# A change to a kernel

A Trainium2 kernel in raw Bass. Each change is traced through the code before it is run; then its result is given, and at the end why.

## The inputs

From the reference program:

~~~python
kernel_name = 'mk_gnn_preln_d4_gnn_r16_e0aee0'
~~~

The reference program's inputs, by name, type and shape:

~~~text
x: float32 [6250, 16]
src: int32 [206250]
dst: int32 [206250]
edge_attr_16: float32 [206250, 16]
edge_attr_6: float32 [206250, 6]
L0_gnn_W_gcn: float32 [16, 48]
L0_gnn_W1: float32 [48, 32]
L0_gnn_b1: float32 [32]
L0_gnn_W2: float32 [32, 16]
L0_gnn_b2: float32 [16]
L1_gnn_W1: float32 [6, 64]
L1_gnn_b1: float32 [64]
L1_gnn_W2: float32 [64, 256]
L1_gnn_b2: float32 [256]
L1_gnn_bias: float32 [16]
L1_gnn_gamma: float32 [16]
L1_gnn_beta: float32 [16]
L2_gnn_W1: float32 [64, 32]
L2_gnn_b1: float32 [64]
L2_gnn_W2: float32 [16, 64]
L2_gnn_b2: float32 [16]
L3_gnn_W_msg: float32 [16, 256]
L3_gnn_b_msg: float32 [256]
L3_gnn_W_attn: float32 [16, 256]
L3_gnn_b_attn: float32 [256]
~~~

## The kernel

This version passes the check below. Parts that the changes do not touch are left out, as marked.

~~~python
from contextlib import ExitStack
import concourse.bass as bass
from concourse import mybir
from concourse.alu_op_type import AluOpType as ALU
F32 = mybir.dt.float32
BF16 = mybir.dt.bfloat16
F16 = mybir.dt.float16
I32 = mybir.dt.int32
ACT = mybir.ActivationFunctionType
AX = mybir.AxisListType
P = 128
N = 6250
C = -(-N // P)
NP = C * P
E = 206250
L = -(-E // P)
D = 16
J = 26
NB = L // J
J3 = 13
NB3 = L // J3
T2 = 18
# ... lines 23 to 27 left out
NC = 7
NBLK = 8
GW = 4
NPIECE = 3
GP = 3
JP = J - GP * GW
assert NB * J == L and NB % 2 == 0 and NB3 * J3 == L and NB3 % 2 == 0
class Chain:
    def __init__(self, eng, sem):
        self.eng, self.sem, self.n, self.base = eng, sem, 0, 0
    def do(self, ins):
        ins.then_inc(self.sem, 1)
        self.n += 1
        return self.n
    def wait(self, n):
        self.eng.wait_ge(self.sem, self.base + n)
    def sync(self):
        self.eng.wait_ge(self.sem, self.base + self.n)
    def to(self, ins):
        self.do(ins)
        self.sync()
    def tell(self, sem):
        self.sync()
        self.eng.sem_inc(sem, 1)
    def loop(self, i, per):
        self.start, self.per, self.base = self.n, per, i * per
    def end(self, turns):
        assert self.n - self.start == self.per, (self.n - self.start, self.per)
        self.n, self.base = self.start + turns * self.per, 0
def gnn_kernel(nc, a, out):
# ... lines 58 to 60 left out
    def ps(name, shape, c, dt=F32):
        return c.enter_context(nc.psum_tensor(name, shape, dt))
    def sem(name, c=ctx):
# ... lines 64 to 70 stand in the diff
    run_max = dram("run_max", (P * L, S3 // 3))
    run_den = dram("run_den", (P * L, S3 // 3))
    run_num = dram("run_num", (P * L, S3 // 3))
    merged = dram("merged", (NP, T2))
    src_key = dram("src_key", (L, P), F16)
    src_blk8 = dram("src_blk8", (L, P), F16)
    with ctx:
        ident = sb("ident", [P, P])
# ... lines 79 to 84 left out
        agg = sb("agg", [P, C, D])
        tmp = sb("tmp", [P, C, D])
# ... lines 87 to 101 left out
        through = sb("through", [P, P])
# ... lines 103 to 105 left out
        srci = sb("srci", [P, L], I32)
        pieces = sb("pieces", [P, NPIECE, NC * NBLK, D], BF16)
        key_of = sb("key_of", [P, NC])
        blk_of = sb("blk_of", [P, 1])
        pick = sb("pick", [P, D])
# ... lines 111 to 132 left out
                def _(e):
                    for s in used:
                        e.sem_clear(s)
            sems.close()
            used.clear()
        def block_cols(i, b):
            return bass.ds(i * (2 * J) + b * J, J)
# ... lines 140 to 150 left out
            def of(self, per, more):
                return self.k * per + more if self.i is None else self.i * (2 * per) + (self.k * per + more)
            def half(self, per, more):
                return self.k // 2 * per + more if self.i is None else self.i * per + (self.k // 2 * per + more)
            def cols(self, size=J, more=0):
                return bass.ds(self.of(size, more), size)
            def plus(self, d):
                return At(self.k + d, self.i)
        def walk(e, n, step, ch=None, per=0, head=0, tail=2):
# ... lines 160 to 170 left out
        def bank_free(k, banks, per):
            last = k - banks if k >= banks else max(q for q in range(per) if q % banks == k) - per
            return last + 1 + banks
        c, sbl, psl, seml = stage("prep")
        with c:
# ... lines 176 to 201 left out
            with nc.Block() as block:
# ... lines 203 to 325 left out
                def _(e):
# ... lines 327 to 333 left out
                    e.wait_ge(s_mm, NB + 2)
                    e.sem_inc(s_cnt, 1)
# ... lines 336 to 341 left out
                def _(e):
                    e.wait_ge(s_deg, 2)
                    e.activation(dinv[:, :], v1[:, :], ACT.Sqrt).then_inc(s_sqrt, 1)
# ... lines 345 to 357 stand in the diff
                        ch.to(e.tensor_tensor(h[:, :, :], tmp[:, :, :], tmp[:, :, :], ALU.mult))
                        ch.to(e.tensor_reduce(v2[:, :], h[:, :, :], AX.X, ALU.add))
                        ch.tell(s_var)
                        e.wait_ge(s_std, 1)
                        ch.to(e.reciprocal(v1[:, :], v1[:, :]))
                        ch.to(e.tensor_tensor(tmp[:, :, :], tmp[:, :, :], bc_f(v1), ALU.mult))
# ... lines 364 to 384 stand in the diff
                            e.wait_ge(s_row, 1)
                            for q in range(C):
                                e.indirect_dma_start(out=starts, out_offset=indices(first_edge, q), in_=row[:, q, :],
                                                     in_offset=None, bounds_check=P * L - 1,
                                                     oob_is_err=False).then_inc(s_begin, 16)
                            e.wait_ge(s_tab, 16)
                            e.indirect_dma_start(out=at_run[:, :], out_offset=None, in_=tab[2],
                                                 in_offset=indices(first_node, 0)).then_inc(s_at, 16)
                            e.wait_ge(s_begin, 16 * C)
                            e.wait_ge(s_at, 16)
                            e.indirect_dma_start(out=starts, out_offset=indices(run_start, 0), in_=at_run[:, :],
                                                 in_offset=None, bounds_check=P * L - 1,
                                                 oob_is_err=False).then_inc(s_at, 16)
# ... lines 398 to 403 stand in the diff
        s_turns = sem("turns")
        def turn_wait(e, s, value):
            e.wait_ge(s, value)
            e.sem_inc(s_turns, 1)
        def indices(idx, b):
            return bass.IndirectOffsetOnAxis(ap=idx[:, b:b + 1], axis=0)
        def scan_block(e, ch, cols, msg, run, before):
            for f in range(D):
                ch.do(e.tensor_tensor_scan(run[:, :, f], same[:, cols], msg[:, :, f], before[:, J - 1, f:f + 1],
                                           ALU.mult, ALU.add))
        def node_sums(k, last):
            c, sbl, psl, seml = stage(f"sums{k}")
# ... lines 416 to 426 left out
                    def _(e):
                        e.transpose(pa[0:D, 0:P], last, ident[:, :]).then_inc(s_t, 1)
                        e.wait_ge(s_sh, 1)
                        e.transpose(pb[:, 0:D], shifted[:, :], ident[0:D, 0:D]).then_inc(s_back, 1)
# ... lines 431 to 455 left out
                    def _(e):
                        e.wait_ge(s_cd, 16)
                        e.dma_start(more[:, :, :], by_node(corr[k])).then_inc(s_more, 16)
        norm_and_table(0)
        c, sbl, psl, seml = stage("gcn")
        with c:
# ... lines 462 to 477 left out
                seml(f"{n}0", f"{n}1") for n in ("rows", "got", "run", "st", "kept"))
            run_rows = runs[0].rearrange("(p l) f -> p l f", p=P)
            with nc.Block() as block:
                @block.sync
                def _(e):
                    def load_rows(at):
                        cols = bass.ds(at.of(J, JP), J - JP)
                        for t, rows in ((key, src_key), (blk, src_blk8)):
                            e.dma_start(t[at.b].rearrange("p g n -> p (g n)"),
                                        rows[cols, :].rearrange("l n -> (l n)")[None, :].to_broadcast([P, (J - JP) * P])
                                        ).then_inc(s_rows[at.b], 16)
# ... lines 489 to 512 left out
                def _(e):
# ... lines 514 to 518 left out
                    def chosen(at, g):
                        q = (at.b * GP + g) % 2
                        if g == 0:
                            e.wait_ge(s_rows[at.b], at.half(32, 32))
                        e.wait_ge(s_acc, at.of(GP, g + 1))
                        for n in range(NC):
                            hit = e.tensor_scalar(hot[q][:, n, :], key[at.b][:, g, :], key_of[:, n:n + 1], None, ALU.is_equal)
                        hit.then_inc(s_hot, 1)
                    def mask(at, g):
                        q = (at.b * GP + g) % 2
                        e.wait_ge(s_acc, at.of(GP, g + 3))
                        e.wait_ge(s_sel, at.of(GP, g + 1))
                        e.scalar_tensor_tensor(out=held[q][:, :], in0=blk[at.b][:, g, :], scalar=blk_of[:, 0:1],
                                               in1=pacc[q][:, :], op0=ALU.is_equal, op1=ALU.mult).then_inc(s_mask, 1)
# ... lines 533 to 557 stand in the diff
                    ch.do(e.tensor_scalar(v2[:, :], v2[:, :], 1e-5, None, ALU.max))
                    ch.tell(s_deg)
# ... lines 560 to 562 left out
                def _(e):
                    e.wait_ge(s_clear, 1)
                    e.sem_inc(s_mm, 2)
                    e.sem_inc(s_acc, 2)
                    e.sem_inc(s_sel, 2)
                    def summed(at, g):
                        q = (at.b * GP + g) % 2
                        turn_wait(e, s_hot, at.of(GP, g + 1))
# ... lines 571 to 577 left out
                        mm.then_inc(s_acc, 1)
                    def picked(at, g):
                        q = (at.b * GP + g) % 2
                        turn_wait(e, s_mask, at.of(GP, g + 3))
                        turn_wait(e, s_moved, at.of(GP, g + 1))
                        for j in range(GW):
                            mm = e.matmul(psel[q][:, j * D:(j + 1) * D], held[q][:, j * P:(j + 1) * P], pick[:, :],
                                          start=True, stop=True)
                        mm.then_inc(s_sel, 1)
                    def counted(at):
# ... lines 588 to 607 stand in the diff
                    def moved(at, g):
                        q = (at.b * GP + g) % 2
                        if g == 0 and at.k >= 2:
                            e.wait_ge(s_run[at.b], at.half(1, 0))
                        e.wait_ge(s_sel, at.of(GP, g + 3))
                        e.copy(got[at.b][:, JP + g * GW:JP + (g + 1) * GW, :].rearrange("p j f -> p (j f)"),
                               psel[q][:, 0:GW * D]).then_inc(s_moved, 1)
                    def low_digits(at, j0, j1):
                        for j in range(j0, j1):
                            if j == 0:
                                e.wait_ge(s_lo, at.of(1, 0))
                            e.activation(apart2[:, j, :], iota_f[:, :], ACT.Square, scale=-1.0,
                                         bias=src_lo[:, bass.ds(at.of(J, j), 1)]).then_inc(s_sq, 1)
                        if j1 == J:
                            e.wait_ge(s_sq, at.of(J, J))
                            e.wait_ge(s_mm, at.of(1, 1))
# ... lines 624 to 634 stand in the diff
                    e.activation(dis[:, :], v2[:, :], ACT.Sqrt).then_inc(s_sqrt, 1)
            banks.close()
            node_sums(0, run[1][:, J - 1, :])
        c, sbl, psl, seml = stage("gcn_nodes")
        with c:
            G = 7
            Wg, W1, b1 = sbl("Wg", [D, 48]), sbl("W1", [48, 32]), sbl("b1", [32, 1])
            W2 = sbl("W2", [33, D])
            part = [sbl(f"part{b}", [P, G, D]) for b in range(2)]
            aT, fT, uT = sbl("aT", [D, G * P]), sbl("fT", [48, G * P]), sbl("uT", [33, G * P])
            pt, pf, pu = ([psl(f"{n}{q}") for q in range(2)] for n in "tfu")
            po = psl("o")
            s_w, s_v, s_part, s_t, s_at, s_f, s_ft, s_u, s_ut, s_o, s_free = seml(
                "w", "v", "part", "t", "at", "f", "ft", "u", "ut", "o", "free")
            split = ((0, 4), (4, 7))
            with nc.Block() as block:
                @block.sync
                def _(e):
                    for t, n in ((Wg[:, :], "L0_gnn_W_gcn"), (W1[:, :], "L0_gnn_W1"),
                                 (b1[:, :], "L0_gnn_b1"), (W2[0:32, :], "L0_gnn_W2"), (W2[32:33, :], "L0_gnn_b2")):
                        e.dma_start(t, a[n]).then_inc(s_w, 16)
# ... lines 656 to 681 left out
                def _(e):
                    e.wait_ge(s_w, 80)
                    with e.Fori(0, C // G) as i:
# ... lines 685 to 698 left out
                        for g in range(G):
                            mm = e.matmul(po[:, g * D:(g + 1) * D], uT[:, g * P:(g + 1) * P], W2[:, :],
                                          start=True, stop=True)
                        mm.then_inc(s_o, 1)
                @block.scalar
                def _(e):
                    e.wait_ge(s_w, 80)
                    with e.Fori(0, C // G) as i:
                        for q, (lo, hi) in enumerate(split):
                            e.wait_ge(s_u, i * 2 + (q + 1))
                            e.activation(uT[0:32, lo * P:hi * P], pu[q][0:32, 0:(hi - lo) * P], ACT.Relu,
                                         bias=b1[:, 0:1]).then_inc(s_ut, 1)
        renew_semaphores()
# ... lines 712 to 848 stand in the diff
        with c:
            bias, gamma, beta = (sbl(n, [P, D]) for n in ("bias", "gamma", "beta"))
            part, mean, std = (sbl(n, [P, D]) for n in ("part", "mean", "std"))
            pm, pv = psl("m"), psl("v")
            s_w, s_v, s_p, s_m, s_std = seml("w", "v", "p", "m", "std")
            def bc_n(t):
                return t[:, None, :].to_broadcast([P, C, D])
            with nc.Block() as block:
                @block.sync
                def _(e):
                    for t, n in ((bias, "bias"), (gamma, "gamma"), (beta, "beta")):
                        e.dma_start(t[:, :], a[f"L1_gnn_{n}"].to_broadcast([P, D])).then_inc(s_w, 16)
                @block.tensor
                def _(e):
                    for k, t in enumerate((pm, pv)):
                        e.wait_ge(s_p, k + 1)
                        e.matmul(t[:, 0:D], ones[:, :], part[:, :], start=True, stop=True).then_inc(s_m, 1)
                @block.scalar
                def _(e):
                    e.wait_ge(s_m, 2)
                    e.activation(std[:, :], pv[:, 0:D], ACT.Sqrt, bias=eps[:, 0:1], scale=1.0 / N).then_inc(s_std, 1)
# ... lines 870 to 896 left out
        c, sbl, psl, seml = stage("sheaf")
        H2 = 64
        JH = J // 2
        NW = 4
        with c:
# ... lines 902 to 928 left out
                seml(f"{n}0", f"{n}1") for n in ("idx", "begun", "got_a", "got_b", "run", "st", "kept"))
# ... lines 930 to 934 left out
            JA = 2 * parts[0][1]
# ... lines 936 to 997 left out
                    def hidden(at, g):
                        q = (at.b * NG + g) % 2
                        turn_wait(e, s_gTc, at.of(NG, g + 3))
                        turn_wait(e, s_zc, at.of(NG, g + 1))
                        e.matmul(pz[q][:, 0:2 * P], Wz[:, :], gT[q][:, :], start=True, stop=True).then_inc(s_z, 1)
# ... lines 1003 to 1129 left out
                    def high_digits(at, half):
                        hi = src_hi[:, bass.ds(at.of(J, half * JH), JH)]
                        ch.do(e.tensor_tensor(hot_hi[half][:, :, :], iota_f[:, None, 0:C].to_broadcast([P, JH, C]),
                                              hi[:, :, None].to_broadcast([P, JH, C]), ALU.is_equal))
# ... lines 1134 to 1230 left out
        c, sbl, psl, seml = stage("attn")
        CH = D * D
        TAKES = {"act": (1, 3, 5), "dve": (0, 2, 4, 6, 7, 8, 9, 10, 11, 12)}
        BANKS = {"act": 1, "dve": 3}
# ... lines 1235 to 1237 left out
        with c:
# ... lines 1239 to 1255 left out
            s_idx, s_ef, s_got, s_sc = (seml(f"{n}0", f"{n}1") for n in ("idx", "ef", "got", "sc"))
# ... lines 1257 to 1294 left out
                    def gather(at):
                        turn_wait(e, s_idx[at.b], at.half(16, 16))
                        for j in range(J3):
                            e.indirect_dma_start(out=got[at.b][:, j, :], out_offset=None, in_=tab[3],
                                                 in_offset=indices(idx[at.b], j)).then_inc(s_got[at.b], 16)
# ... lines 1300 to 1453 left out
            G = 7
# ... lines 1455 to 1463 left out
            with nc.Block() as block:
# ... lines 1465 to 1489 left out
                def _(e):
                    e.wait_ge(s_put, 16)
                    e.dma_start(more[:, :, :], by_node(merged)).then_inc(s_more, 16)
                    e.wait_ge(s_more, 16)
# ... lines 1494 to 1502 left out
                def _(e):
# ... lines 1504 to 1550 left out
                    for k in range(C // G):
# ... lines 1552 to 1557 left out
                        e.sem_inc(s_done, 1)
# ... lines 1559 to 1563 left out
                    ch.to(e.tensor_tensor(x[:, :, :], x[:, :, :], agg[:, :, :], ALU.add))
        c, sbl, psl, seml = stage("store")
        s_out, = seml("out")
        with nc.Block() as block:
            @block.sync
# ... lines 1569 to 1575 stand in the diff
def kernel(**inputs):
    import numpy as np
    import concourse.bacc as bacc
    from concourse.bass_utils import run_bass_kernel_spmd
    got = {k: np.asarray(v) for k, v in inputs.items()}
# ... lines 1581 to 1584 left out
    src = np.concatenate([got["src"], np.full(pad, NP - 1, np.int32)])
    dst = np.concatenate([[-1], got["dst"], np.full(pad, NP - 1), [-1]]).astype(np.int32)
    nodes = np.concatenate([got["x"], np.zeros((NP - N, D), np.float32)])
    arrays = {
        "x": np.ascontiguousarray(nodes.reshape(C, P, D).transpose(1, 0, 2)),
        "src": src.reshape(P, L),
        "srcT": np.ascontiguousarray(src.reshape(P, L).T).reshape(P, L),
        "dst": np.stack([dst[p * L:p * L + L + 2] for p in range(P)]),
        "ef16": edges(got["edge_attr_16"]),
        "ef6": edges(got["edge_attr_6"]),
# ... lines 1595 to 1600 stand in the diff
    nc = bacc.Bacc("TRN2", target_bir_lowering=False, num_devices=1)
    a = {k: nc.dram_tensor(f"in_{k}", v.shape, mybir.dt.from_np(v.dtype), kind="ExternalInput").ap()
         for k, v in arrays.items()}
# ... lines 1604 to 1608 left out
~~~

## The check

Each version is built for the chip and then run in the instruction-level simulator with its race detector on. The run must end, and the outputs must be finite and agree with the reference within bounds. A version can fail by a data race, a semaphore race, a deadlock, NaN or inf, wrong values, a read of memory that it has not written, or a refusal by the build. The simulator fills memory that was never written with NaN and refuses most reads of bytes that still belong to an earlier tile. The race detector takes semaphore waits and drains, with what follows from them, as order. Queue order serves between TensorE's matmuls and transposes, except in the row-tile case below; on another engine it does not order a compute instruction's write after an earlier compute instruction's read, whatever the distance. It also counts as data races, when nothing orders them, two engines on one PSUM bank and 32-partition quadrant, reads included; two matmuls from different row tiles of one tiling mode into one bank and quadrant; and two Pool instructions in which different Q7 cores both read or both write the same 16 partitions, the cores being counted from each operand's start partition. A wait on an engine's compute instruction covers its earlier compute instructions. Most reads of SBUF or PSUM bytes last written under another tensor's name are refused, padding included.

## Change 1, to the kernel above

~~~diff
--- before.py
+++ after.py
@@ -64,7 +64,7 @@
         return c.enter_context(nc.semaphore(name))
     def dram(name, shape, dt=F32):
         return nc.dram_tensor(name, shape, dt, kind="Internal").ap()
-    tab = [dram(f"tab{k}", (NP, T2 if k == 2 else D)) for k in range(4)]
+    tab = [dram(f"tab{k}", (NP, (D, 2 * D, T2, D)[k])) for k in range(4)]
     runs = [dram(f"runs{k}", (P * L, D)) for k in range(3)]
     corr = [dram(f"corr{k}", (NP, D)) for k in range(3)]
     starts = dram("starts", (P * L, T2))
@@ -345,13 +345,22 @@
         def norm_and_table(k):
             c, sbl, psl, seml = stage(f"norm{k}")
             with c:
-                row = sbl("row", [P, C, T2]) if k == 2 else tmp if k == 0 else h
+                row = sbl("row", [P, C, T2 if k == 2 else 2 * D]) if k in (1, 2) else tmp if k == 0 else h
                 s_v, s_var, s_std, s_row, s_tab, s_begin, s_at = seml("v", "var", "std", "row", "tab", "begin", "at")
                 at_run = sbl("at_run", [P, T2])
+                if k == 1:
+                    NT = -(-C // NBLK)
+                    wide_b2 = sbl("wide_b2", [P, NBLK, D])
+                    hT = sbl("hT", [P, NT, P])
+                    pT, pB = [psl(f"turn{q}") for q in range(2)], [psl(f"times{q}") for q in range(2)]
+                    s_w, s_zero, s_h, s_t, s_hT, s_b = seml("w", "zero", "h", "t", "hT", "b")
                 with nc.Block() as block:
                     @block.vector
                     def _(e):
                         ch = Chain(e, s_v)
+                        if k == 1:
+                            ch.do(e.memset(wide_b2[:, :, :], 0.0))
+                            ch.tell(s_zero)
                         ch.to(e.tensor_reduce(v1[:, :], x[:, :, :], AX.X, ALU.add))
                         ch.to(e.tensor_scalar(v1[:, :], v1[:, :], 1.0 / D, None, ALU.mult))
                         ch.to(e.tensor_tensor(tmp[:, :, :], x[:, :, :], bc_f(v1), ALU.subtract))
@@ -364,21 +373,62 @@
                         ch.to(e.tensor_scalar(h[:, :, :], tmp[:, :, :], 0.0, None, ALU.max))
                         if k == 0:
                             ch.do(e.tensor_tensor(row[:, :, :], h[:, :, :], bc_f(dinv), ALU.mult))
+                        if k == 1:
+                            e.sem_inc(s_h, 1)
+                            ch.do(e.tensor_copy(row[:, :, 0:D], h[:, :, :]))
                         if k == 2:
                             ch.do(e.tensor_copy(row[:, :, 0:D], h[:, :, :]))
                             ch.do(e.tensor_copy(row[:, :, D:D + 1], dis[:, :, None]))
                             ch.do(e.memset(row[:, :, D + 1:T2], 1.0))
-                        ch.tell(s_row)
-                        if k == 0:
-                            ch.to(e.tensor_copy(pieces[:, 0, 0:C, :], row[:, :, :]))
-                            ch.to(e.tensor_tensor(agg[:, :, :], row[:, :, :], pieces[:, 0, 0:C, :], ALU.subtract))
+                        if k != 1:
+                            ch.tell(s_row)
+                        if k in (0, 1):
+                            whole = row if k == 0 else h
+                            ch.to(e.tensor_copy(pieces[:, 0, 0:C, :], whole[:, :, :]))
+                            ch.to(e.tensor_tensor(agg[:, :, :], whole[:, :, :], pieces[:, 0, 0:C, :], ALU.subtract))
                             ch.to(e.tensor_copy(pieces[:, 1, 0:C, :], agg[:, :, :]))
                             ch.to(e.tensor_tensor(agg[:, :, :], agg[:, :, :], pieces[:, 1, 0:C, :], ALU.subtract))
                             ch.to(e.tensor_copy(pieces[:, 2, 0:C, :], agg[:, :, :]))
+                        if k == 1:
+                            for q in range(2):
+                                e.wait_ge(s_b, q + 1)
+                                n0, n1 = q * 4 * NBLK, min(C, (q + 1) * 4 * NBLK)
+                                ch.do(e.tensor_copy(row[:, n0:n1, D:], pB[q][:, 0:(n1 - n0) * D].rearrange(
+                                    "p (c f) -> p c f", f=D)))
+                            ch.tell(s_row)
                     @block.scalar
                     def _(e):
                         e.wait_ge(s_var, 1)
                         e.activation(v1[:, :], v2[:, :], ACT.Sqrt, bias=eps[:, 0:1], scale=1.0 / D).then_inc(s_std, 1)
+                        if k == 1:
+                            for q in range(2):
+                                e.wait_ge(s_t, q + 1)
+                                n0, n1 = q * 4, min(NT, (q + 1) * 4)
+                                rest = (C - (n1 - 1) * NBLK) * D
+                                if rest < P:
+                                    n1 -= 1
+                                    e.copy(hT[0:rest, n1, :], pT[q][0:rest, n1 % 4 * P:(n1 % 4 + 1) * P]).then_inc(s_hT, 1)
+                                e.copy(hT[:, n0:n1, :].rearrange("p n m -> p (n m)"),
+                                       pT[q][:, 0:(n1 - n0) * P]).then_inc(s_hT, 1)
+                    if k == 1:
+                        @block.tensor
+                        def _(e):
+                            e.wait_ge(s_h, 1)
+                            for q in range(2):
+                                for n in range(q * 4, min(NT, (q + 1) * 4)):
+                                    n0, n1 = n * NBLK, min(C, (n + 1) * NBLK)
+                                    mm = e.transpose(pT[q][0:(n1 - n0) * D, n % 4 * P:(n % 4 + 1) * P],
+                                                     h[:, n0:n1, :].rearrange("p c f -> p (c f)"), ident[:, :])
+                                mm.then_inc(s_t, 1)
+                            e.wait_ge(s_w, 16 * NBLK)
+                            for q in range(2):
+                                e.wait_ge(s_hT, 2 * q + 1)
+                                for n in range(q * 4, min(NT, (q + 1) * 4)):
+                                    c = min(C, (n + 1) * NBLK) - n * NBLK
+                                    mm = e.matmul(pB[q][:, n % 4 * P:n % 4 * P + c * D], hT[0:c * D, n, :],
+                                                  wide_b2[0:c * D, 0:c, :].rearrange("p b f -> p (b f)"),
+                                                  start=True, stop=True)
+                                mm.then_inc(s_b, 1)
                     if k == 2:
                         @block.gpsimd
                         def _(e):
@@ -398,6 +448,11 @@
                             e.wait_ge(s_at, 32)
                     @block.sync
                     def _(e):
+                        if k == 1:
+                            e.wait_ge(s_zero, 1)
+                            for b in range(NBLK):
+                                e.dma_start(wide_b2[b * D:(b + 1) * D, b, :],
+                                            a["L1_gnn_b2"].rearrange("k (i o) -> (k i) o", i=D)).then_inc(s_w, 16)
                         e.wait_ge(s_row, 1)
                         e.dma_start(by_node(tab[k]), row[:, :, :]).then_inc(s_tab, 16)
                         e.wait_ge(s_tab, 16)
@@ -533,25 +588,28 @@
                     def high_digits(at):
                         e.wait_ge(s_mm, at.of(1, 1))
                         one_hot(e, digits[at.b][:, :, P:], src_hi, at.cols(), C).then_inc(s_hi, 1)
-                    def by_matmul(at, between=()):
-                        for g in range(GP + 1):
-                            if g < GP:
-                                chosen(at, g)
-                            for make in between[g:g + 1]:
-                                make()
-                            if g >= 1:
-                                mask(at, g - 1)
+                    def ahead(at, g):
+                        mask(at, g)
+                        nxt, g = (at, g + 2) if g + 2 < GP else (at.plus(1), g + 2 - GP)
+                        if nxt.k < NB:
+                            chosen(nxt, g)
                     def step(at):
-                        if at.k < NB - 1:
-                            by_matmul(at.plus(1), [lambda: high_digits(at)])
-                        else:
-                            high_digits(at)
+                        more = at.k < NB - 1
+                        if more:
+                            for g in range(GP - 1):
+                                ahead(at.plus(1), g)
                         e.wait_ge(s_got[at.b], at.half(16 * JP, 16 * JP))
                         e.wait_ge(s_moved, at.of(GP, GP + 2))
                         e.wait_ge(s_kept[at.b], at.half(1, 1))
                         scan_block(e, ch, at.cols(), got[at.b], run[at.b], run[1 - at.b])
                         ch.tell(s_run[at.b])
-                    by_matmul(At(0))
+                        if more:
+                            ahead(at.plus(1), GP - 1)
+                        high_digits(at)
+                    for g in range(2):
+                        chosen(At(0), g)
+                    for g in range(GP):
+                        ahead(At(0), g)
                     walk(e, NB, step, ch, D)
                     e.wait_ge(s_mm, NB + 2)
                     ch.to(e.tensor_tensor(v2[:, :], cnt_d[:, :], pcnt[:, 0:C], ALU.add))
@@ -588,20 +646,23 @@
                         turn_wait(e, s_hi, at.of(1, 1))
                         turn_wait(e, s_lo, at.of(1, 1))
                         count(e, pcnt, digits[at.b]).then_inc(s_mm, 1)
-                    def by_matmul(at):
-                        summed(at, 0)
-                        for g in range(1, GP):
-                            summed(at, g)
-                            picked(at, g - 1)
                     def step(at):
+                        nxt = at.plus(1)
                         if at.k < NB - 1:
-                            by_matmul(at.plus(1))
-                        counted(at)
+                            summed(nxt, 0)
+                        picked(at, GP - 1)
                         if at.k < NB - 1:
-                            picked(at.plus(1), GP - 1)
-                    by_matmul(At(0))
-                    picked(At(0), GP - 1)
-                    walk(e, NB, step)
+                            for g in range(1, GP):
+                                summed(nxt, g)
+                                picked(nxt, g - 1)
+                        if at.k > 0:
+                            counted(at.plus(-1))
+                    summed(At(0), 0)
+                    for g in range(1, GP):
+                        summed(At(0), g)
+                        picked(At(0), g - 1)
+                    walk(e, NB, step, head=2)
+                    counted(At(NB - 1))
                 @block.scalar
                 def _(e):
                     e.sem_inc(s_moved, 2)
@@ -624,11 +685,12 @@
                             e.activation(digits[at.b][:, :, 0:P], apart2[:, :, :], ACT.Relu, scale=-1.0,
                                          bias=ones[:, 0:1]).then_inc(s_lo, 1)
                     def step(at):
+                        moved(at, GP - 1)
                         for g in range(GP):
                             low_digits(at, J * g // GP, J * (g + 1) // GP)
-                            if at.k < NB - 1:
+                            if at.k < NB - 1 and g < GP - 1:
                                 moved(at.plus(1), g)
-                    for g in range(GP):
+                    for g in range(GP - 1):
                         moved(At(0), g)
                     walk(e, NB, step, head=2)
                     e.wait_ge(s_deg, 1)
@@ -712,137 +774,255 @@
         norm_and_table(1)
         c, sbl, psl, seml = stage("nnconv")
         H1 = 64
-        QT = 8
-        WT = J * P // QT
+        JJ = J // 2
+        QT = 4
+        WT = JJ * P // QT
+        GN = 2
+        JN = J - GN * GW
+        NG = -(-J // 4)
         with c:
-            W1, W2 = sbl("W1", [7, H1]), sbl("W2", [P, 256])
-            idx = [sbl(f"idx{b}", [P, J], I32) for b in range(2)]
-            got = [sbl(f"got{b}", [P, J, D]) for b in range(2)]
-            ef = [sbl(f"ef{b}", [7, J, P]) for b in range(2)]
-            tT = [sbl(f"tT{b}", [P, J * P]) for b in range(2)]
-            prod = [sbl(f"prod{q}", [P, 2, D, D]) for q in range(3)]
+            W1, W2 = sbl("W1", [H1, H1]), sbl("W2", [P, 256])
+            idx = [sbl(f"idx{b}", [P, JN], I32) for b in range(2)]
+            got = [sbl(f"got{b}", [P, J, 2 * D]) for b in range(2)]
+            ef = [sbl(f"ef{b}", [H1, JJ, P]) for b in range(2)]
+            tT = [sbl(f"tT{b}", [P, JJ * P]) for b in range(2)]
+            prod = [sbl(f"prod{q}", [P, 4, D, D]) for q in range(3)]
             msg = [sbl(f"msg{b}", [P, J, D]) for b in range(2)]
             run = [sbl(f"run{b}", [P, J, D]) for b in range(2)]
-            pt = [psl(f"t{q}") for q in range(2)]
-            BK = 4
+            key = [sbl(f"key{b}", [P, GN, GW * P], F16) for b in range(2)]
+            blk = [sbl(f"blk{b}", [P, GN, GW * P], F16) for b in range(2)]
+            hot = [sbl(f"hot{q}", [P, NC, GW * P], BF16) for q in range(2)]
+            held = [sbl(f"held{q}", [P, GW * P]) for q in range(2)]
+            pick2 = sbl("pick2", [P, 2 * D])
             banks = ExitStack()
-            pw = [ps(f"nnconv_w{q}", [P, 512], banks) for q in range(BK)]
-            s_v, s_w, s_one, s_t, s_relu, s_edge, s_msg = seml("v", "w", "one", "t", "relu", "edge", "msg")
-            s_idx, s_ef, s_got, s_run, s_st, s_kept = (seml(f"{n}0", f"{n}1") for n in ("idx", "ef", "got", "run", "st", "kept"))
+            pt = [ps(f"nnconv_t{q}", [P, 512], banks) for q in range(2)]
+            pacc = ps("nnconv_acc", [P, 512], banks)
+            psel = ps("nnconv_sel", [P, 512], banks)
+            pw = [ps(f"nnconv_w{q}", [P, 1024], banks) for q in range(2)]
+            s_v, s_w, s_one, s_relu, s_msg, s_hot, s_acc, s_mask, s_sel, s_moved, s_idx = seml(
+                "v", "w", "one", "relu", "msg", "hot", "acc", "mask", "sel", "moved", "idx")
+            s_t, s_edge = (seml(f"{n}_even", f"{n}_odd") for n in ("t", "edge"))
+            s_ef, s_rows, s_got, s_run, s_st, s_kept = (
+                seml(f"{n}0", f"{n}1") for n in ("ef", "rows", "got", "run", "st", "kept"))
             run_rows = runs[1].rearrange("(p l) f -> p l f", p=P)
-            JJ = J // 2
+            lane = (slice(0, 6), slice(32, 38))
             with nc.Block() as block:
                 @block.sync
                 def _(e):
                     e.wait_ge(s_one, 1)
-                    for t, n in ((W1[0:6, :], "L1_gnn_W1"), (W1[6:7, :], "L1_gnn_b1"),
-                                 (W2[0:H1, :], "L1_gnn_W2"), (W2[H1:H1 + 1, :], "L1_gnn_b2")):
-                        e.dma_start(t, a[n]).then_inc(s_w, 16)
-                    def load_idx(at):
-                        e.dma_start(idx[at.b][:, :], a["src"][:, at.cols()]).then_inc(s_idx[at.b], 16)
+                    for r0 in (0, 32):
+                        e.dma_start(W1[r0:r0 + 6, :], a["L1_gnn_W1"]).then_inc(s_w, 16)
+                        e.dma_start(W1[r0 + 6:r0 + 7, :], a["L1_gnn_b1"]).then_inc(s_w, 16)
+                    for half in range(2):
+                        e.dma_start(W2[half * H1:(half + 1) * H1, :], a["L1_W2_oi"]).then_inc(s_w, 16)
+                    for b in range(NBLK):
+                        e.dma_start(pick2[b * D:(b + 1) * D, D:],
+                                    a["L1_gnn_b2"].rearrange("k (i o) -> (k i) o", i=D)).then_inc(s_w, 16)
                     def load_ef(at):
-                        e.dma_start(ef[at.b][0:6, :, :], a["ef6"][:, at.cols(), :]).then_inc(s_ef[at.b], 16)
+                        cols = a["ef6"][:, at.cols(), :].rearrange("k (j t) p -> k t j p", t=2)
+                        for t in range(2):
+                            e.dma_start(ef[at.b][lane[t], :, :], cols[:, t, :, :]).then_inc(s_ef[at.b], 16)
+                    def load_rows(at):
+                        cols = bass.ds(at.of(J, JN), J - JN)
+                        for t, rows in ((key, src_key), (blk, src_blk8)):
+                            e.dma_start(t[at.b].rearrange("p g n -> p (g n)"),
+                                        rows[cols, :].rearrange("l n -> (l n)")[None, :].to_broadcast([P, (J - JN) * P])
+                                        ).then_inc(s_rows[at.b], 16)
                     def step(at):
+                        if at.k < NB - 2:
+                            turn_wait(e, s_mask, at.of(GN, GN + 1))
+                            load_rows(at.plus(2))
                         if at.k < NB - 3:
-                            turn_wait(e, s_t, at.of(QT, 2 * QT))
+                            turn_wait(e, s_t[1], at.of(QT, 2 * QT))
                             load_ef(at.plus(3))
                         e.wait_ge(s_run[at.b], at.half(1, 1))
                         e.dma_start(run_rows[:, at.cols(), :], run[at.b][:, :, :]).then_inc(s_st[at.b], 16)
-                        if at.k < NB - 2:
-                            load_idx(at.plus(2))
                         e.wait_ge(s_st[at.b], at.half(16, 16))
                         e.sem_inc(s_kept[at.b], 1)
                     for b in range(2):
-                        load_idx(At(b))
+                        load_rows(At(b))
                         load_ef(At(b))
                         e.sem_inc(s_kept[b], 1)
-                    e.wait_ge(s_t, QT)
+                    e.wait_ge(s_t[1], QT)
+                    e.wait_ge(s_t[0], QT)
                     load_ef(At(2))
                     walk(e, NB, step, head=2, tail=4)
                 @block.gpsimd
                 def _(e):
-                    with e.Fori(0, NB // 2) as i:
-                        for b in range(2):
-                            turn_wait(e, s_idx[b], i * 16 + 16)
-                            for j in range(J):
-                                e.indirect_dma_start(out=got[b][:, j, :], out_offset=None, in_=tab[1],
-                                                     in_offset=indices(idx[b], j)).then_inc(s_got[b], 16)
+                    def gather(at):
+                        if at.k >= 2:
+                            e.wait_ge(s_run[at.b], at.half(1, 0))
+                        e.tensor_copy(idx[at.b][:, :], srci[:, bass.ds(at.of(J, 0), JN)]).then_inc(s_idx, 1)
+                        turn_wait(e, s_idx, at.of(1, 1))
+                        for j in range(JN):
+                            e.indirect_dma_start(out=got[at.b][:, j, :], out_offset=None, in_=tab[1],
+                                                 in_offset=indices(idx[at.b], j)).then_inc(s_got[at.b], 16)
+                    walk(e, NB, gather, head=2)
                 @block.tensor
                 def _(e):
-                    e.wait_ge(s_w, 64)
+                    e.wait_ge(s_w, 16 * (6 + NBLK))
+                    e.sem_inc(s_acc, 2)
+                    e.sem_inc(s_sel, 2)
                     def hidden(at, q):
                         if q == 0:
-                            turn_wait(e, s_ef[at.b], at.half(16, 16))
-                        turn_wait(e, s_relu, at.of(QT, q + 1))
-                        e.matmul(pt[q % 2][0:H1, 0:WT], W1[:, :],
-                                 ef[at.b].rearrange("k j p -> k (j p)")[:, q * WT:(q + 1) * WT],
-                                 start=True, stop=True).then_inc(s_t, 1)
+                            turn_wait(e, s_ef[at.b], at.half(32, 32))
+                        turn_wait(e, s_relu, at.of(2 * QT, 2 * q + 2))
+                        for t, r0 in enumerate((0, 32)):
+                            e.matmul(pt[t][t * H1:(t + 1) * H1, 0:WT], W1[r0:r0 + 7, :],
+                                     ef[at.b].rearrange("k j p -> k (j p)")[r0:r0 + 7, q * WT:(q + 1) * WT],
+                                     start=True, stop=True).then_inc(s_t[t], 1)
                     def matrices(at, g):
-                        k = at.b * JJ + g
                         if g == 0:
-                            turn_wait(e, s_relu, at.of(QT, QT + 2))
-                        turn_wait(e, s_msg, at.plus(-at.b).of(JJ, bank_free(k, BK, 2 * JJ)))
-                        for j in range(2):
-                            mm = e.matmul(pw[k % BK][:, j * 256:(j + 1) * 256],
-                                          tT[at.b][:, (2 * g + j) * P:(2 * g + j + 1) * P], W2[:, :],
+                            turn_wait(e, s_relu, at.of(2 * QT, 2 * QT + 2))
+                        turn_wait(e, s_msg, at.of(NG, g + 1))
+                        to = pw[(at.b * NG + g) % 2]
+                        for j in range(2 * g, min(2 * g + 2, JJ)):
+                            mm = [e.matmul(to[:, t * 512 + (j - 2 * g) * 256:t * 512 + (j - 2 * g + 1) * 256],
+                                           tT[at.b][t * H1:(t + 1) * H1, j * P:(j + 1) * P], W2[t * H1:(t + 1) * H1, :],
+                                           start=True, stop=True) for t in range(2)]
+                        for t in range(2):
+                            mm[t].then_inc(s_edge[t], 1)
+                    def summed(at, g):
+                        q = (at.b * GN + g) % 2
+                        turn_wait(e, s_hot, at.of(GN, g + 1))
+                        turn_wait(e, s_mask, at.of(GN, g + 1))
+                        for n in range(NC):
+                            for part in range(NPIECE):
+                                mm = e.matmul(pacc[:, :],
+                                              pieces[:, part, n * NBLK:(n + 1) * NBLK, :].rearrange("p b f -> p (b f)"),
+                                              hot[q][:, n, :], start=n + part == 0,
+                                              stop=n == NC - 1 and part == NPIECE - 1)
+                        mm.then_inc(s_acc, 1)
+                    def picked(at, g):
+                        q = (at.b * GN + g) % 2
+                        turn_wait(e, s_mask, at.of(GN, g + 2))
+                        turn_wait(e, s_moved, at.of(GN, g + 1))
+                        for j in range(GW):
+                            at_col = q * GW * 2 * D + j * 2 * D
+                            mm = e.matmul(psel[:, at_col:at_col + 2 * D], held[q][:, j * P:(j + 1) * P], pick2[:, :],
                                           start=True, stop=True)
-                        mm.then_inc(s_edge, 1)
+                        mm.then_inc(s_sel, 1)
                     def step(at):
-                        for g in range(JJ):
+                        nxt = at.plus(1)
+                        more = at.k < NB - 1
+                        for g in range(NG):
                             matrices(at, g)
-                            if at.k < NB - 1 and g < QT:
-                                hidden(at.plus(1), g)
+                            if not more:
+                                continue
+                            if g in (1, 4):
+                                summed(nxt, g // 3)
+                            if g in (2, 5):
+                                picked(nxt, g // 3)
+                            if g in (0, 2, 3, 5):
+                                hidden(nxt, (0, 2, 3, 5).index(g))
                     for q in range(QT):
                         hidden(At(0), q)
+                    for g in range(GN):
+                        summed(At(0), g)
+                        picked(At(0), g)
                     walk(e, NB, step)
                 @block.scalar
                 def _(e):
                     e.wait_ge(s_one, 1)
                     e.sem_inc(s_relu, 2)
-                    with e.Fori(0, NB // 2) as i:
-                        for b in range(2):
-                            for q in range(QT):
-                                e.wait_ge(s_t, i * (2 * QT) + (b * QT + q + 1))
-                                e.activation(tT[b][0:H1, q * WT:(q + 1) * WT], pt[q % 2][0:H1, 0:WT],
-                                             ACT.Relu).then_inc(s_relu, 1)
+                    e.sem_inc(s_moved, 2)
+                    def moved(at, g):
+                        q = (at.b * GN + g) % 2
+                        if g == 0 and at.k >= 2:
+                            e.wait_ge(s_run[at.b], at.half(1, 0))
+                        e.wait_ge(s_sel, at.of(GN, g + 3))
+                        e.copy(got[at.b][:, JN + g * GW:JN + (g + 1) * GW, :].rearrange("p j f -> p (j f)"),
+                               psel[:, q * GW * 2 * D:(q + 1) * GW * 2 * D]).then_inc(s_moved, 1)
+                    def rectified(at, q):
+                        for t in range(2):
+                            e.wait_ge(s_t[t], at.of(QT, q + 1))
+                            e.activation(tT[at.b][t * H1:(t + 1) * H1, q * WT:(q + 1) * WT],
+                                         pt[t][t * H1:(t + 1) * H1, 0:WT], ACT.Relu).then_inc(s_relu, 1)
+                    def step(at):
+                        for q in range(QT):
+                            rectified(at, q)
+                            if q == 1:
+                                moved(at, 0)
+                        moved(at, 1)
+                    for q in range(QT):
+                        rectified(At(0), q)
+                    for g in range(GN):
+                        moved(At(0), g)
+                    step(At(1))
+                    step(At(2))
+                    with e.Fori(0, (NB - 4) // 2) as i:
+                        for k in (3, 4):
+                            step(At(k, i))
+                    step(At(NB - 1))
                 @block.vector
                 def _(e):
                     ch = Chain(e, s_v)
-                    ch.do(e.memset(W2[:, :], 0.0))
+                    ch.do(e.memset(W1[:, :], 0.0))
+                    ch.do(e.tensor_copy(pick2[:, 0:D], pick[:, :]))
                     for b in range(2):
                         ch.do(e.memset(ef[b][:, :, :], 1.0))
-                        ch.do(e.memset(tT[b][H1:, :], 0.0))
-                    ch.sync()
-                    for b in range(2):
-                        ch.do(e.memset(tT[b][H1:H1 + 1, :], 1.0))
                     ch.do(e.memset(run[1][:, J - 1, :], 0.0))
                     ch.sync()
                     e.sem_inc(s_one, 1)
-                    e.sem_inc(s_msg, BK)
-                    with e.Fori(0, NB // 2) as i:
-                        ch.loop(i, 2 * (D + JJ))
-                        for b in range(2):
-                            e.wait_ge(s_got[b], i * (16 * J) + 16 * J)
-                            e.wait_ge(s_kept[b], i + 1)
-                            added = []
-                            for g in range(JJ + 1):
-                                if g < JJ:
-                                    e.wait_ge(s_edge, i * (2 * JJ) + (b * JJ + g + 1))
-                                    if g >= 3:
-                                        ch.wait(added[g - 3])
-                                    e.tensor_tensor(prod[g % 3][:, :, :, :],
-                                                    pw[(b * JJ + g) % BK][:, :].rearrange("p (j i o) -> p j i o", j=2, i=D),
-                                                    got[b][:, 2 * g:2 * g + 2, :][:, :, :, None].to_broadcast([P, 2, D, D]),
-                                                    ALU.mult).then_inc(s_msg, 1)
-                                if g >= 1:
-                                    e.wait_ge(s_msg, i * (2 * JJ) + (b * JJ + g + BK))
-                                    added.append(ch.do(e.tensor_reduce(
-                                        msg[b][:, 2 * g - 2:2 * g, :],
-                                        prod[(g - 1) % 3][:, :, :, :].rearrange("p j i o -> p j o i"), AX.X, ALU.add)))
-                            ch.sync()
-                            scan_block(e, ch, block_cols(i, b), msg[b], run[b], run[1 - b])
-                            ch.tell(s_run[b])
-                    ch.end(NB // 2)
+                    e.sem_inc(s_msg, 2)
+                    e.sem_inc(s_mask, 1)
+                    def chosen(at, g):
+                        q = (at.b * GN + g) % 2
+                        if g == 0:
+                            e.wait_ge(s_rows[at.b], at.half(32, 32))
+                        e.wait_ge(s_acc, at.of(GN, g + 1))
+                        for n in range(NC):
+                            hit = e.tensor_scalar(hot[q][:, n, :], key[at.b][:, g, :], key_of[:, n:n + 1], None, ALU.is_equal)
+                        hit.then_inc(s_hot, 1)
+                    def mask(at, g):
+                        q = (at.b * GN + g) % 2
+                        e.wait_ge(s_acc, at.of(GN, g + 3))
+                        e.wait_ge(s_sel, at.of(GN, g + 1))
+                        e.scalar_tensor_tensor(out=held[q][:, :], in0=blk[at.b][:, g, :], scalar=blk_of[:, 0:1],
+                                               in1=pacc[:, :], op0=ALU.is_equal, op1=ALU.mult).then_inc(s_mask, 1)
+                    def ahead(at, g):
+                        mask(at, g)
+                        if at.k < NB - 1:
+                            chosen(at.plus(1), g)
+                    def times(at, g):
+                        q = (at.b * NG + g) % 2
+                        n = min(4 * g + 4, J) - 4 * g
+                        for t in range(2):
+                            e.wait_ge(s_edge[t], at.of(NG, g + 1))
+                        if g == 0:
+                            e.wait_ge(s_got[at.b], at.half(16 * JN, 16 * JN))
+                            e.wait_ge(s_moved, at.of(GN, GN + 2))
+                        w = pw[q].rearrange("p (t c o i) -> p c t o i", t=2, c=2, o=D)[:, 0:n // 2]
+                        hs = got[at.b][:, 4 * g:4 * g + n, 0:D].rearrange("p (c t) i -> p c t i", t=2)
+                        e.tensor_tensor(prod[g % 3][:, 0:n, :, :].rearrange("p (c t) o i -> p c t o i", t=2), w,
+                                        hs[:, :, :, None, :].to_broadcast([P, n // 2, 2, D, D]),
+                                        ALU.mult).then_inc(s_msg, 1)
+                    def total(at, g):
+                        n = min(4 * g + 4, J) - 4 * g
+                        e.wait_ge(s_msg, at.of(NG, g + 3))
+                        return ch.do(e.tensor_reduce(msg[at.b][:, 4 * g:4 * g + n, :], prod[g % 3][:, 0:n, :, :], AX.X, ALU.add))
+                    def step(at):
+                        more = at.k < NB - 1
+                        e.wait_ge(s_kept[at.b], at.half(1, 1))
+                        added = []
+                        for g in range(NG + 1):
+                            if g < NG:
+                                if g >= 3:
+                                    ch.wait(added[g - 3])
+                                times(at, g)
+                            if g >= 1:
+                                added.append(total(at, g - 1))
+                            if more and g in (2, 5):
+                                ahead(at.plus(1), g // 3)
+                        ch.sync()
+                        ch.to(e.tensor_tensor(msg[at.b][:, :, :], msg[at.b][:, :, :], got[at.b][:, :, D:], ALU.add))
+                        scan_block(e, ch, at.cols(), msg[at.b], run[at.b], run[1 - at.b])
+                        ch.tell(s_run[at.b])
+                    for g in range(GN):
+                        chosen(At(0), g)
+                    for g in range(GN):
+                        ahead(At(0), g)
+                    walk(e, NB, step, ch, D + NG + 1)
             banks.close()
             node_sums(1, run[1][:, J - 1, :])
         c, sbl, psl, seml = stage("bn")
@@ -1569,7 +1749,7 @@
             def _(e):
                 e.dma_start(out, x[:, :, :]).then_inc(s_out, 16)
                 e.wait_ge(s_out, 16)
-_WEIGHTS = ["L0_gnn_W_gcn", "L0_gnn_W1", "L0_gnn_W2", "L1_gnn_W1", "L1_gnn_W2", "L3_gnn_W_msg", "L3_gnn_W_attn"]
+_WEIGHTS = ["L0_gnn_W_gcn", "L0_gnn_W1", "L0_gnn_W2", "L1_gnn_W1", "L3_gnn_W_msg", "L3_gnn_W_attn"]
 _COLUMNS = ["L0_gnn_b1"]
 _ROWS = ["L0_gnn_b2", "L1_gnn_b1", "L1_gnn_b2", "L1_gnn_bias", "L1_gnn_gamma", "L1_gnn_beta", "L2_gnn_b1",
          "L2_gnn_b2", "L3_gnn_b_msg", "L3_gnn_b_attn"]
@@ -1595,6 +1775,7 @@
         "L2_W1T": np.ascontiguousarray(got["L2_gnn_W1"].T),
         "L2_W2T": np.ascontiguousarray(got["L2_gnn_W2"].T),
     }
+    arrays["L1_W2_oi"] = np.ascontiguousarray(got["L1_gnn_W2"].reshape(64, D, D).transpose(0, 2, 1)).reshape(64, D * D)
     arrays.update({k: got[k] for k in _WEIGHTS})
     arrays.update({k: got[k].reshape(-1, 1) for k in _COLUMNS})
     arrays.update({k: got[k].reshape(1, -1) for k in _ROWS})
~~~

### Trace

1. Hunks in order, without judgement.
- `tab[1]` widens to 2*D.
- `norm_and_table(1)` gains `wide_b2`, `hT`, PSUM `pT`/`pB`, six semaphores, a tensor block, eight DMAs and the writes of `pieces`.
- gcn vector reorders `chosen`/`mask`/`high_digits`. gcn tensor moves `picked(at, 2)` and `counted` one turn later. gcn scalar moves `moved(at, 2)` into the step.
- nnconv is rewritten: two lanes, `ef`/`tT` halved, `prod` of four edges, single `pacc` and single `psel`, two-bank `pw[2]`, `pick2`, and selection by matmul for 8 of 26 columns.
- The host adds `L1_W2_oi` and drops `L1_gnn_W2`.

2. Norm 1 arithmetic. C=49, NT=7. Transposes n=0..3 fill `pT[0]`, n=4..6 fill `pT[1]`; n=6 gives 16 rows. Scalar at q=0: rest=(49-24)*16=400, one copy, `s_hT`=1. At q=1: rest=16, copies of `hT[0:16, 6, :]` from columns 256..384 and of n=4,5, `s_hT`=3. The PE waits `2 * q + 1` = 1 and 3, which match. The last matmul reads `hT[0:16]` only, so unwritten rows 16..127 of n=6 stay unread.

3. Is `wide_b2` filled before use? The memset is followed by `ch.tell(s_zero)`, sync waits for it, and the PE waits `s_w` for 128, all eight DMAs. `h` is complete because `ch.to` synced before `e.sem_inc(s_h, 1)`. `pB` reads follow `s_b` q+1, and a bank is not rewritten. `row[:, n0:n1, D:]` gets 32 then 17 columns, 512 and 272 values. `ch.tell(s_row)` drains them before the table DMA. This closes.

4. gcn order. Globally m=3k+g. The hot slot for m is chosen after `s_acc` >= m+1, with 2 preset, so sum m-2 is done. At step k the PE does summed(k+1,0), picked(k,2), then the rest. picked(k,2) needs mask(k,2), which the vector issued at the end of step k-1, or in the prologue for k=0. The scan of step k waits for all three `moved`, and the scalar does moved(k,2) at the head of its step. No cycle appears there. counted(k-1) comes in PE step k; `high_digits(k)` waits `s_mm` >= k+1, so count k-2 is done, which was issued in step k-1. The final `counted(At(NB - 1))` brings `s_mm` to NB+2.

5. chosen(k+2,0) is now issued in vector step k before the scan of k. It waits on `s_rows`. Whether the gcn sync step loads rows of k+2 before waiting on `s_run` of k lies in left-out lines 489 to 512. Not decided here.

6. nnconv lanes. WT=13*128/4=416 columns, within one bank. Lane t uses rows from 0 or 32 and writes `pt[t]`, a separate bank, so different row tiles do not share one. W1 and `ef` rows 6 and 38 are set before `s_one`. `hidden` number m waits `s_relu` >= 2m+2 with 2 preset, so both ReLUs of every earlier trip are done. `matrices` puts lane t at columns t*512 of the 1024-wide tile, again one bank per row tile. For trip m it waits `s_msg` >= m+1 with 2 preset, so product m-2, the previous user of that pair of banks, is done. NG=7 is odd, and `(at.b * NG + g) % 2` still alternates.

7. `pacc` is one bank. Does summed(m) collide with mask(m-1)? Here m=2k+g. `turn_wait(e, s_mask, at.of(GN, g + 1))` asks m+1, preset is 1, so masks 0..m-1 are finished. The single bank is protected exactly by the preset of 1. mask(m) waits `s_acc` >= m+3, preset 2, so sum m is done. Closed.

8. `psel` is also one bank: 512 fp32 columns, halves 0..127 and 128..255 by q. Does the same protection exist? The PE waits `turn_wait(e, s_moved, at.of(GN, g + 1))`, again m+1, but scalar presets `e.sem_inc(s_moved, 2)`. So picked(m) requires only moves 0..m-2. Move m-1 reads the other half of the same bank.

9. Prologue by hand. The PE runs hidden 0..3, summed 0, picked 0 (`s_sel` 2 to 3), summed 1, picked 1. The scalar runs rectified 0..3, then moved(0,0) on `s_sel` >= 3: `e.copy(... psel[:, 0:128])`. For picked(0,1) the waits are `s_mask` >= 3, `s_moved` >= 2 (met by the preset), and earlier `s_hot` >= 2 and `s_mask` >= 2 in summed 1.

10. Could another chain order moved(0,0) before picked(0,1)? mask(0,1) waits `s_acc` >= 4 and `s_sel` >= 2; neither comes from scalar's copy. `chosen` waits on rows and `s_acc`. The vector's first wait on `s_moved` beyond the preset is in `times`, after the mask that picked(0,1) needs. The PE's last scalar wait before it is hidden(0,3), for ReLUs that precede the copy. Nothing orders them.

11. Middle trip, k to k+1: the PE issues hidden(2), matrices 4, summed 1, matrices 5, picked 1. hidden(2) requires ReLU q=1, but scalar issues moved(nxt,0) after that ReLU. ReLU q=2, which would cover the move, is first awaited by hidden(3), after picked 1. The pair is open again. The Trainium skill's PSUM page says TensorE writing and ScalarE reading one bank and quadrant at the same time is an error even at disjoint columns, and the check counts it as a race. Both touch all 128 partitions.

12. Remaining places. PSUM adds to 2+1+1+4=8 banks; whether some bank is held elsewhere is unseen. load_rows(k+2) waits `s_mask` >= 2k+3, both masks of k done. load_ef(k+3) waits `s_t[1]` >= 4k+8, block k+1's matmuls, same slot. `got` rewrites wait `s_run`. The o-major W2 matches the `(t c o i)` view and the reduction over i. The bias half arrives through `pick2` or the table.

13. Forecast. The met-first fault is the shared `psel` bank between picked(m) and moved(m-1), unordered from the first block of nnconv. The unseen gcn row load and the full PSUM are only possible faults. A data race of the bank-conflict kind is expected.

Verdict before the run: it fails with a data race (chance of passing: 8 in 100).

### Result

The version failed with a data race.

~~~text
PsumBankConflict: PSUM bank conflict (core 0): PE WRITE(nnconv_sel) and the earlier Activation READ(nnconv_sel) both use PSUM bank 3, partitions 0-31, and nothing orders them: the earlier instruction is Activation instruction #1890 and engine PE is only synchronized with Activation instructions through #1887.
Prior Instruction I-4183 : ACT TensorCopy wait:S[nnconv_sel]>=3 out=[dt.float32@nnconv_got0_set+576:[[832, 128], [1, 128]]] in=[dt.float32@nnconv_sel_set:[[512, 128], [1, 128]]]  update:S[nnconv_moved]++1
Current Instruction I-3664 :  PE Matmult out=[dt.float32@nnconv_sel_set+128:[[512, 128], [1, 32]]] in=[dt.float32@nnconv_pick2_set:[[32, 128], [1, 32]], dt.float32@nnconv_held1_set:[[512, 128], [1, 128]]] start_tensor_calc=True stop_tensor_calc=True tile_size=(128, 128) tile_position=(0, 0) 
~~~

## Trying a fix

Steps 8 to 11 found this. PE I-3664 is picked(0,1), writing `psel` from column 128; Activation I-4183 is moved(0,0), reading columns 0 to 127. With preset 2, the wait for `s_moved` leaves that copy out; preset 1 must include it, and `times` must count one less.

~~~diff
--- before.py
+++ after.py
@@ -926,5 +926,5 @@
                     e.wait_ge(s_one, 1)
                     e.sem_inc(s_relu, 2)
-                    e.sem_inc(s_moved, 2)
+                    e.sem_inc(s_moved, 1)
                     def moved(at, g):
                         q = (at.b * GN + g) % 2
@@ -992,5 +992,5 @@
                         if g == 0:
                             e.wait_ge(s_got[at.b], at.half(16 * JN, 16 * JN))
-                            e.wait_ge(s_moved, at.of(GN, GN + 2))
+                            e.wait_ge(s_moved, at.of(GN, GN + 1))
                         w = pw[q].rearrange("p (t c o i) -> p c t o i", t=2, c=2, o=D)[:, 0:n // 2]
                         hs = got[at.b][:, 4 * g:4 * g + n, 0:D].rearrange("p (c t) i -> p c t i", t=2)
~~~

picked(m) now waits for moves 0 to m-1, so every copy out of the bank ends before the next write. `times` still waits for both moves of its block. The new wait adds no cycle: moved(nxt,0) needs picked(nxt,0), the second ReLU and an older scan, all issued before picked(nxt,1). Unprinted lines, or a later fault that the stop in nnconv hid, remain the risk. Chance of passing: 85 in 100.

The patched version passed the check.

The run confirms that ordering each pick after the previous copy removes the conflict, in the simulator; the patched version was not run on a chip. The patch cures the fault, because the writer now really waits for the reader. It gives up the overlap of pick m with move m-1. Raising the `s_moved` wait in `picked` by one, with the preset and the wait in `times` left alone, would supply the same order.

## Why change 1 failed

The deciding rule is that two engines may not use one PSUM bank and quadrant together, even at disjoint columns. It stands in the check and on the PSUM page of the Trainium skill. By that page a chip is harmed when the two overlap in time: an error status and mostly wrong data in the reading copy. Before the change nnconv had no such selection, and gcn's same form of wait was safe because consecutive picks alternate between two tiles, `psel[q]`.

The trace in hindsight. The forecast was right, by the cause reported. Steps 8 to 10 decided it. Step 11's pair in a middle trip recounts correctly too: hidden(2) needs only the ReLUs of q=0 and 1. No message shows that pair.

One detail in step 6 holds only in part: "W1 and `ef` rows 6 and 38 are set before `s_one`". The `ef` rows have their ones by then, but W1 is only zeroed; its bias rows come by DMA after `s_one`, and the PE's `s_w` wait for 224 covers them.

Step 5 rested on left-out lines, and step 12 left the bank total open. The patched version has both unchanged and passes, so neither fails this check.

To carry over. When a change merges two alternating PSUM tiles into halves of one bank, recount the writer's wait together with the semaphore's preset: where both sides touch the same quadrant, that wait or another chain of waits must cover the previous read by the other engine, not only the one before that, although the columns are disjoint.
